# A change to a kernel

A Trainium2 kernel in raw Bass. Each change is traced through the code before it is run; then its result is given, and at the end why.

## The inputs

From the reference program:

~~~python
kernel_name = 'mk_prb_d2_jaxref_r4_bc7f5e'
~~~

The reference program's inputs, by name, type and shape:

~~~text
L0_attn_x: float32 [16, 512, 256]
L0_attn_Wq: float32 [256, 1024]
L0_attn_Wk: float32 [256, 256]
L0_attn_Wv: float32 [256, 256]
L0_attn_Wo: float32 [1024, 256]
L0_attn_polarity_direction: float32 [16]
L0_attn_gtp_gamma: float32 [16]
L0_ffn_g1: float32 [256]
L0_ffn_w_qkv: float32 [256, 768]
L0_ffn_w_o: float32 [256, 256]
L0_ffn_g2: float32 [256]
L0_ffn_w_router: float32 [256, 8]
L0_ffn_w1: float32 [8, 256, 512]
L0_ffn_w2: float32 [8, 512, 256]
L1_attn_w_qkv: float32 [768, 256]
L1_attn_w_out: float32 [256, 256]
L1_attn_b_out: float32 [256]
L1_ffn_W_r: float32 [256, 256]
L1_ffn_W_k: float32 [256, 256]
L1_ffn_W_v: float32 [256, 256]
L1_ffn_mu_r: float32 [256]
L1_ffn_mu_k: float32 [256]
~~~

## The kernel

This version passes the check below. Parts that the changes do not touch are left out, as marked.

~~~python
from contextlib import ExitStack
import concourse.bass as bass
from concourse import mybir
F32 = mybir.dt.float32
BF16 = mybir.dt.bfloat16
F16 = mybir.dt.float16
I32 = mybir.dt.int32
U32 = mybir.dt.uint32
ALU = mybir.AluOpType
ACT = mybir.ActivationFunctionType
AX = mybir.AxisListType
P = 128
B, T, D = 16, 512, 256
NT = T // P
NC = D // P
HS, DS = 16, 16
# ... lines 17 to 30 left out
QUERY = "hhhmml"
KEY = "hmlhmh"
class Room:
    pass
def wait(eng, sem, n):
    if n > 0:
        eng.wait_ge(sem, n)
class Attention:
# ... lines 39 to 52 left out
        self.out_copied = sem(name + "_out_copied")
        self.out_ready = sem(name + "_out_ready")
    def at(self, u):
# ... lines 56 to 58 left out
def pe_attention(pe, nc, A, R, scores, value, between):
    U, H, rows = A.units, A.H, A.rows
    lag = LOOK + 2
    for n in range(U + lag + H):
# ... lines 63 to 66 left out
        if 0 <= q < U // H:
# ... lines 68 to 74 left out
            part = -(-nt // H)
# ... lines 76 to 147 left out
class SmallSetup:
    QUERY = "hhhmml"
    KEY = "hmlhmh"
# ... lines 151 to 171 left out
    def rotate(self, dve, a):
        nc, w = self.nc, self.work[a]
        dve.wait_ge(self.s.product, 4 * a + 4)
        nc.vector.tensor_tensor(w[0], w[0], w[2], ALU.subtract).then_inc(self.s.rot_ready, 1)
        nc.vector.tensor_tensor(w[1], w[1], w[3], ALU.add).then_inc(self.s.rot_ready, 1)
    def high(self, act, a):
        for e in range(2):
            act.wait_ge(self.s.rot_ready, 2 * a + e + 1)
            self.nc.scalar.copy(self.R.parts[2 * a + e][:, 0, :], self.work[a][e]).then_inc(self.s.high_done, 1)
    def rest(self, dve, a):
        for e in range(2):
            dve.wait_ge(self.s.high_done, 2 * a + e + 1)
            self.nc.vector.tensor_tensor(self.work[a][2 + e], self.work[a][e], self.R.parts[2 * a + e][:, 0, :], ALU.subtract).then_inc(self.s.rest_ready, 1)
    def mid(self, act, a):
        for e in range(2):
            act.wait_ge(self.s.rest_ready, 2 * a + e + 1)
            self.nc.scalar.copy(self.R.parts[2 * a + e][:, 1, :], self.work[a][2 + e]).then_inc(self.s.mid_done, 1)
# ... lines 189 to 227 left out
class SmallAttention:
# ... lines 229 to 242 left out
        self.out_copied = sem(name + "_out_copied")
# ... lines 244 to 247 left out
    def at(self, u):
# ... lines 249 to 258 left out
def pe_small_attention(pe, nc, A, R, at_end=None, bank_free=None):
    H = A.H
    for n in range(A.units + SPREAD_LAG + 3):
# ... lines 262 to 293 left out
        if 0 <= q < A.quads:
# ... lines 295 to 300 left out
            part = -(-nt // H)
# ... lines 302 to 365 left out
def pool_small_attention(pool, nc, A, R, between=None):
    for q in range(A.quads):
        m = R.neg_max[:, q * A.H:(q + 1) * A.H]
        rest = R.sums[:, q * A.H:(q + 1) * A.H]
# ... lines 370 to 382 left out
    R.bank = [ps(f"bank{i}", [P, 512], F32) for i in range(8)]
    R.S, R.PT, R.OT, R.SPREAD = R.bank[0:BANKS], R.bank[4:6], R.bank[6], R.bank[7]
# ... lines 385 to 388 left out
    R.sums = sb("sums", [P, 256], F32)
# ... lines 390 to 396 left out
    R.w_qkv = sb("w_qkv", [P, NC, 3 * D], F32)
    R.w_o = sb("w_o", [P, 4, D], F32)
# ... lines 399 to 427 left out
def layer0(nc, a, x1_d, xf_d, gt_d, K):
    ctx = ExitStack()
    with ctx:
        def sb(name, shape, dt):
            return ctx.enter_context(nc.sbuf_tensor("l0_" + name, shape, dt))
        def ps(name, shape, dt):
            return ctx.enter_context(nc.psum_tensor("l0_" + name, shape, dt))
# ... lines 435 to 440 left out
        R.ident, R.ident_b, R.minus_half = K.ident, K.ident_b, K.minus_half
# ... lines 442 to 458 left out
        xnT = sb("xnT", [P, NC, T], F32)
# ... lines 460 to 466 left out
        R.outT = sb("outT", [P, 8, T], F32)
# ... lines 468 to 630 left out
        def sum_up(dve):
            for t in range(NT):
                dve.wait_ge(s.out0_ready, 2 * (t // 2) + 2)
                nc.vector.tensor_tensor(xp[:, t, :], R.bank[6 + t // 2][:, (t % 2) * D:(t % 2 + 1) * D], xp[:, t, :], ALU.add).then_inc(s.sum_ready, 1)
# ... lines 635 to 914 left out
def experts(nc, a, x1_d, xf_d, gt_d, K):
    ctx = ExitStack()
    with ctx:
        def sb(name, shape, dt):
            return ctx.enter_context(nc.sbuf_tensor("moe_" + name, shape, dt))
# ... lines 920 to 924 left out
        bank = [ctx.enter_context(nc.psum_tensor(f"moe_bank{i}", [P, 512], F32)) for i in range(8)]
        ident = K.ident
# ... lines 927 to 936 left out
        before = sb("before", [P, P], F32)
# ... lines 938 to 942 left out
        count = sb("count", [P, 1], F32)
# ... lines 944 to 946 left out
        rest = sb("rest", [P, NT, P], F32)
# ... lines 948 to 969 left out
        counted, totals, turned, spread = sem("counted"), sem("totals"), sem("turned"), sem("spread")
# ... lines 971 to 1186 left out
                    choose(NT * C)
            nc.all_engine_barrier(sems_to_clear=range(lo, hi))
class Ring:
    def __init__(self, banks, ready, free):
# ... lines 1191 to 1208 stand in the diff
    with ctx:
        def sb(name, shape, dt):
            return ctx.enter_context(nc.sbuf_tensor("l1_" + name, shape, dt))
        def ps(name, shape, dt):
            return ctx.enter_context(nc.psum_tensor("l1_" + name, shape, dt))
        numbers = []
        def sem(name):
            v = ctx.enter_context(nc.semaphore("l1_" + name))
            numbers.append(v.num)
            return v
# ... lines 1219 to 1225 stand in the diff
        pts = sb("pts", [P, 2, H, NT, P], F32)
        max_parts = sb("max_parts", [P, 2, P], BF16)
        neg_max = sb("neg_max", [P, 2 * UNITS], F32)
        max_rest = sb("max_rest", [P, 2, H], F32)
        recip = sb("recip", [P, 2, NT * H], F32)
        wide = sb("wide", [P, 2, T], F32)
# ... lines 1232 to 1238 stand in the diff
        w_o = sb("w_o", [P, 4, D], F32)
        w_rkv = sb("w_rkv", [P, 3, NC, D], F32)
        mu = sb("mu", [P, 2, NC], F32)
        one_mu = sb("one_mu", [P, 2, NC], F32)
# ... lines 1243 to 1245 left out
        total = [sb(f"total{k}", [P, NT, D], F32) for k in range(2)]
# ... lines 1247 to 1251 left out
        xnT = sb("xnT", [P, NC, T + 1], F32)
        mixT = sb("mixT", [P, 2, NC, T], F32)
        prevT = sb("prevT", [P, 2, NC, T], F32)
# ... lines 1255 to 1258 left out
        s.scores_ready, s.max_ready, s.split, s.max_turned, s.max_placed, s.t_ready, s.exp_ready, s.pv_ready, s.out_copied = (
            sem(n) for n in ("scores_ready", "max_ready", "split", "max_turned", "max_placed", "t_ready", "exp_ready", "pv_ready", "out_copied"))
        s.w_ready = sem("w_ready")
        W = Ring(bank[6:8], s.w_ready, [sem("w_free0"), sem("w_free1")])
# ... lines 1263 to 1265 left out
        s.rot_ready, s.high_done, s.rest_ready, s.mid_done, s.low_done = (sem(n) for n in ("rot_ready", "high_done", "rest_ready", "mid_done", "low_done"))
        s.stacked = [sem("stacked0"), sem("stacked1")]
        s.prev_ready, s.mix_ready, s.key_done, s.gate_done, s.summed, s.total_ready = (
            sem(n) for n in ("prev_ready", "mix_ready", "key_done", "gate_done", "summed", "total_ready"))
# ... lines 1270 to 1281 stand in the diff
                sp.wait_ge(s.setup, 1)
                v = a["w_out"].rearrange("(g i d) n -> i d g n", g=4, i=4)
                for i in range(4):
                    sp.dma_start(w_o[32 * i:32 * i + DS, :, :], v[i]).then_inc(s.loaded, 16)
                sp.dma_start(w_qkv[:, :, :], a["w_qkv1"].rearrange("(c p) n -> p c n", p=P)).then_inc(s.loaded, 16)
                for k, n in enumerate(("W_r", "W_k", "W_v")):
                    sp.dma_start(w_rkv[:, k, :, :], a[n].rearrange("(c p) n -> p c n", p=P)).then_inc(s.loaded, 16)
# ... lines 1289 to 1295 left out
            def _(pool):
                nc.gpsimd.memset(w_o[:, :, :], 0.0).then_inc(s.setup, 1)
# ... lines 1298 to 1318 left out
        with nc.Block() as block:
            @block.tensor
            def _(pe):
# ... lines 1322 to 1333 left out
                def turned_scores(u):
                    b, g, qt, i = at(u)
# ... lines 1336 to 1343 left out
                def values_of(q):
                    b, g, qt, _ = at(q * H)
                    pe.wait_ge(s.exp_ready, (q + 1) * H)
                    if qt == 0:
                        wait(pe, s.out_copied, q // NT)
                    if q % QUADS == 0:
                        for half in range(2):
                            pe.wait_ge(*W.emptied(("v", b, half)))
                    for j in range(NT):
                        for i in range(H):
# ... lines 1354 to 1433 stand in the diff
                    if 0 <= n < B * UNITS:
                        scores(n)
                    q = n - (H - 1) - TURN
                    if q % H == 0 and 0 <= q < B * UNITS:
                        turn(q // H)
                    u = n - LT
                    if 0 <= u < B * UNITS:
                        turned_scores(u)
                    q = n - LT - PV
                    if q % H == 0 and 0 <= q < B * UNITS:
# ... lines 1444 to 1482 stand in the diff
                    dve.wait_ge(s.scores_ready, n + 1)
                    nc.vector.tensor_reduce(neg_max[:, n % (2 * UNITS):n % (2 * UNITS) + 1], S[n % SB][:, :], AX.X, ALU.max,
                                            negate=True).then_inc(s.max_ready, 1)
                def products(c, k):
# ... lines 1487 to 1490 left out
                    key = ("qk", c, k)
                    dve.wait_ge(s.w_ready, W.count(key))
                    nc.vector.tensor_tensor(w[e][:, :], W.bank(key)[:, :], cos[:, :], ALU.mult)
                    nc.vector.tensor_tensor(w[3 - e][:, :], W.bank(key)[:, :], sin[:, :], ALU.mult).then_inc(W.emptied(key)[0], 1)
                def mix(c, k, d):
                    dve.wait_ge(s.prev_ready, 4 * c + 2 * (1 - k) + d + 1)
                    nc.vector.scalar_tensor_tensor(mixT[:, k, d, :], xnT[:, d, 1:T + 1], mu[:, k, d:d + 1], prevT[:, k, d, :],
                                                   ALU.mult, ALU.add).then_inc(s.mix_ready, 1)
                def reciprocals(b, g):
                    key = ("sums", b, g)
                    dve.wait_ge(s.w_ready, W.count(key))
                    nc.vector.reciprocal(recip[:, g % 2, :], W.bank(key)[:, DS::32]).then_inc(W.emptied(key)[0], 1)
# ... lines 1503 to 1509 stand in the diff
                    dve.wait_ge(s.w_ready, W.count(key))
                    dve.wait_ge(s.total_ready, 2 * b + half + 1)
                    nc.vector.tensor_tensor(to, W.bank(key)[:, :].rearrange("p (t d) -> p t d", t=2), to, ALU.add).then_inc(W.emptied(key)[0], 1)
                def gate_values(c, half):
                    key = ("val", c, half)
                    dve.wait_ge(s.w_ready, W.count(key))
                    dve.wait_ge(s.gate_done, 2 * c + half + 1)
                    g = gate[:, 2 * half:2 * half + 2, :]
                    nc.vector.tensor_tensor(g, W.bank(key)[:, :].rearrange("p (t d) -> p t d", t=2), g, ALU.mult).then_inc(W.emptied(key)[0], 1)
                def statistics(c, t):
                    if t == 0:
                        dve.wait_ge(s.x_loaded[c % 2], 16 * (c // 2 + 1))
                    nc.vector.bn_stats(stats[:, t, :], x[c % 2][:, t, :]).then_inc(s.ln, 1)
# ... lines 1523 to 1529 left out
                def centre(c, t):
                    dve.wait_ge(s.pow_done, c + 1)
                    if t == 0 and c > 0:
                        dve.wait_ge(s.w_ready, W.count(("xT", c - 1, 1)))
                    nc.vector.tensor_scalar(xn[:, t, :], x[c % 2][:, t, :], moments[:, t, 0:1], rstd[:, t:t + 1],
                                            ALU.subtract, ALU.mult).then_inc(s.ln, 1)
                def copy_xT(c):
                    key = ("xT", c, 1)
                    dve.wait_ge(s.w_ready, W.count(key))
                    wait(dve, s.prev_ready, 4 * c)
                    nc.vector.tensor_copy(xnT[:, 1, 1:T + 1], W.bank(key)[:, :]).then_inc(W.emptied(key)[0], 1)
                for n in range(FIRST, LAST):
                    f, r = n // UNITS, n % UNITS
                    c = f + 1
# ... lines 1544 to 1587 stand in the diff
                def place(q):
                    b, g, qt, _ = at(q * H)
                    act.wait_ge(s.max_turned, q + 1)
                    nc.scalar.copy(qs[b % 2][96:128, g * H:(g + 1) * H, qt * P:(qt + 1) * P],
                                   MAXT[96:128, 0:P // 2].bitcast(BF16).unsqueeze(1).to_broadcast([32, H, P])).then_inc(s.max_placed, 1)
                def exponentials(u):
                    q = u // H
                    act.wait_ge(s.t_ready, u + 1)
                    wait(act, s.pv_ready, q - 1)
                    nc.scalar.activation(pts[:, q % 2, u % H, :, :], TB[u % 2][:, :].rearrange("p (j q) -> p j q", j=NT),
# ... lines 1598 to 1606 stand in the diff
                        act.wait_ge(s.stacked[(c - 1) % 2], 16 * 24 * ((c - 1) // 2 + 1))
                    nc.scalar.copy(parts[k][:, 0, :], turned[k // 2][k % 2][:, :]).then_inc(s.high_done, 1)
                def mid(c, k):
                    act.wait_ge(s.rest_ready, 4 * c + k + 1)
                    nc.scalar.copy(parts[k][:, 1, :], turned[k // 2][2 + k % 2][:, :]).then_inc(s.mid_done, 1)
                def copy_v(c, half):
                    key = ("v", c, half)
                    act.wait_ge(s.w_ready, W.count(key))
                    wait(act, s.pv_ready, QUADS * (c - 1))
                    nc.scalar.copy(vpad[c % 2][:, 2 * half:2 * half + 2, :, 0:DS],
                                   W.bank(key)[:, :].rearrange("p (t h d) -> p t h d", t=2, h=HS)).then_inc(W.emptied(key)[0], 1)
                def previous(c, k, d):
                    act.wait_ge(*W.emptied(("xT", c, d)))
                    wait(act, s.key_done, 2 * c)
                    if c > 0:
                        act.wait_ge(s.w_ready, W.count(("val", c - 1, 1)))
                    nc.scalar.activation(prevT[:, k, d, :], xnT[:, d, 0:T], ACT.Copy, scale=one_mu[:, k, d:d + 1]).then_inc(s.prev_ready, 1)
                def relu(c, k):
                    key = ("key", c, k)
                    act.wait_ge(s.w_ready, W.count(key))
                    act.wait_ge(s.mix_ready, 4 * c + 4)
                    nc.scalar.activation(prevT[:, 0, k, :], W.bank(key)[:, :], ACT.Relu).then_inc(W.emptied(key)[0], 1)
                def tanh(c, half):
                    key = ("rec", c, half)
                    act.wait_ge(s.w_ready, W.count(key))
                    wait(act, s.summed, 2 * (c - 1) + 2)
                    nc.scalar.activation(gate[:, 2 * half:2 * half + 2, :], W.bank(key)[:, :].rearrange("p (t d) -> p t d", t=2),
                                         ACT.Tanh, scale=0.5).then_inc(W.emptied(key)[0], 1)
                def copy_xT(c):
                    key = ("xT", c, 0)
                    act.wait_ge(s.w_ready, W.count(key))
                    wait(act, s.mix_ready, 4 * c)
                    nc.scalar.copy(xnT[:, 0, 1:T + 1], W.bank(key)[:, :]).then_inc(W.emptied(key)[0], 1)
                for n in range(FIRST, LAST):
                    f, r = n // UNITS, n % UNITS
                    c = f + 1
                    q = n - (H - 1) - TURN
                    if q % H == 0 and 0 <= q < B * UNITS:
                        place(q // H)
                    u = n - LT
                    if 0 <= u < B * UNITS:
                        exponentials(u)
                    if there(f - 1) and r == 13:
                        copy_out(f - 1, 3)
# ... lines 1651 to 1673 stand in the diff
                def split(q):
                    b = q // QUADS
                    k = (b % 2) * UNITS + q % QUADS * H
                    m = neg_max[:, k:k + H]
                    rest = max_rest[:, q % 2, :]
                    to = max_parts[:, q % 2, 96:96 + 3 * H].rearrange("p (i n) -> p n i", n=3)
                    pool.wait_ge(s.max_ready, (q + 1) * H)
                    wait(pool, s.max_turned, q - 1)
                    nc.gpsimd.tensor_copy(to[:, 0, :], m).then_inc(s.split, 1)
                    pool.wait_ge(s.split, 4 * q + 1)
                    nc.gpsimd.tensor_tensor(rest, m, to[:, 0, :], ALU.subtract).then_inc(s.split, 1)
                    pool.wait_ge(s.split, 4 * q + 2)
                    nc.gpsimd.tensor_copy(to[:, 1, :], rest).then_inc(s.split, 1)
                    pool.wait_ge(s.split, 4 * q + 3)
                    nc.gpsimd.tensor_tensor(to[:, 2, :], rest, to[:, 1, :], ALU.subtract).then_inc(s.split, 1)
                def rotate(c, a2):
                    w = turned[a2]
                    for e in range(2):
                        pool.wait_ge(*W.emptied(("qk", c, 2 * a2 + e)))
                    nc.gpsimd.tensor_tensor(w[0][:, :], w[0][:, :], w[2][:, :], ALU.subtract).then_inc(s.rot_ready, 1)
                    nc.gpsimd.tensor_tensor(w[1][:, :], w[1][:, :], w[3][:, :], ALU.add).then_inc(s.rot_ready, 1)
                def rest(c, a2):
                    w = turned[a2]
                    for e in range(2):
                        pool.wait_ge(s.high_done, 4 * c + 2 * a2 + e + 1)
                        nc.gpsimd.tensor_tensor(w[2 + e][:, :], w[e][:, :], parts[2 * a2 + e][:, 0, :], ALU.subtract).then_inc(s.rest_ready, 1)
# ... lines 1700 to 1704 left out
                def widen(b, g):
                    pool.wait_ge(*W.emptied(("sums", b, g)))
                    nc.gpsimd.tensor_copy(wide[:, g % 2, :].rearrange("p (u d) -> p u d", d=32),
                                          recip[:, g % 2, :].unsqueeze(2).to_broadcast([P, NT * H, 32])).then_inc(s.widened, 1)
                def square(c, k):
                    pool.wait_ge(*W.emptied(("key", c, k)))
                    nc.gpsimd.tensor_tensor(prevT[:, 1, k, :], prevT[:, 0, k, :], prevT[:, 0, k, :], ALU.mult).then_inc(s.key_done, 1)
                def sigmoid(c, half):
                    g = gate[:, 2 * half:2 * half + 2, :]
                    pool.wait_ge(*W.emptied(("rec", c, half)))
                    nc.gpsimd.tensor_scalar(g, g, 0.5, 0.5, ALU.mult, ALU.add).then_inc(s.gate_done, 1)
                def sum_up(c, half):
                    to = total[c % 2][:, 2 * half:2 * half + 2, :]
                    pool.wait_ge(*W.emptied(("val", c, half)))
                    if c > 1:
                        pool.wait_ge(s.stored[c % 2], 16 * (c // 2))
                    nc.gpsimd.tensor_tensor(to, gate[:, 2 * half:2 * half + 2, :], x[c % 2][:, 2 * half:2 * half + 2, :], ALU.add).then_inc(s.summed, 1)
                def add_bias(c, half):
                    to = total[c % 2][:, 2 * half:2 * half + 2, :]
                    pool.wait_ge(s.summed, 2 * c + half + 1)
                    nc.gpsimd.tensor_tensor(to, to, b_out[:, :].unsqueeze(1).to_broadcast([P, 2, D]), ALU.add).then_inc(s.total_ready, 1)
                for n in range(FIRST, LAST):
                    f, r = n // UNITS, n % UNITS
                    c = f + 1
                    q = n - (H - 1)
# ... lines 1730 to 1763 stand in the diff
            def _(sp):
                def load_x(c):
                    wait(sp, s.summed, 2 * (c - 1))
                    sp.dma_start(x[c % 2][:, :, :], x1_d[c * T:(c + 1) * T, :].rearrange("(t p) d -> p t d", p=P)).then_inc(s.x_loaded[c % 2], 16)
                def stack(c, part, side):
                    done = (s.high_done, s.mid_done, s.low_done)[part]
                    to, order = ((qs, QUERY), (ks, KEY))[side]
                    for e in range(2):
                        sp.wait_ge(done, 4 * c + 2 * side + e + 1)
                        for slot in range(6):
                            if order[slot] == "hml"[part]:
                                row = DS * slot + DS // 2 * e
                                sp.dma_start(to[c % 2][row:row + DS // 2, :, :], parts[2 * side + e][:, part, :]).then_inc(s.stacked[c % 2], 16)
                def store(b):
                    for half in range(2):
                        sp.wait_ge(*W.emptied(("out", b, half)))
                    sp.dma_start(out_d[b:b + 1].rearrange("b (t p) d -> p (b t) d", p=P), total[b % 2][:, :, :]).then_inc(s.stored[b % 2], 16)
# ... lines 1781 to 1793 stand in the diff
                sp.wait_ge(s.stored[1], 16 * (B // 2))
def two_layers(nc, a, out_d):
    x1_d = nc.dram_tensor("x1", (B * T + CAP, D), F32).ap()
    xf_d = nc.dram_tensor("xf", (B, T, D), F32).ap()
    gt_d = nc.dram_tensor("gt", (E, B * T), F32).ap()
    ctx = ExitStack()
    with ctx:
        ident = ctx.enter_context(nc.sbuf_tensor("ident", [P, P], F32))
# ... lines 1802 to 1807 left out
        K = Room()
        K.gathered, K.added = gathered, added
        K.ident, K.ident_b, K.scratch, K.minus_half = ident, ident_b, scratch, minus_half
        with nc.Block() as block:
            @block.gpsimd
            def _(pool):
                nc.gpsimd.memset(minus_half[:, :], -0.5)
                nc.gpsimd.memset(ident[:, :], 0.0).then_inc(made, 1)
# ... lines 1816 to 1846 left out
def pairs_apart(w, interleaved):
    import numpy as np
    qk = w[:, 0:2 * D]
    if interleaved:
        qk = qk.reshape(D, 2, HS, DS // 2, 2).transpose(0, 1, 4, 3, 2)
    else:
        qk = qk.reshape(D, 2, HS, 2, DS // 2).transpose(0, 1, 3, 4, 2)
# ... lines 1854 to 1884 left out
~~~

## The check

Each version is built for the chip and then run in the instruction-level simulator with its race detector on. The run must end, and the outputs must be finite and agree with the reference within bounds. A version can fail by a data race, a semaphore race, a deadlock, NaN or inf, wrong values, a read of memory that it has not written, or a refusal by the build. The simulator fills memory that was never written with NaN and refuses most reads of bytes that still belong to an earlier tile. The race detector takes semaphore waits and drains, with what follows from them, as order. Queue order serves between TensorE's matmuls and transposes, except in the row-tile case below; on another engine it does not order a compute instruction's write after an earlier compute instruction's read, whatever the distance. It also counts as data races, when nothing orders them, two engines on one PSUM bank and 32-partition quadrant, reads included; two matmuls from different row tiles of one tiling mode into one bank and quadrant; and two Pool instructions in which different Q7 cores both read or both write the same 16 partitions, the cores being counted from each operand's start partition. A wait on an engine's compute instruction covers its earlier compute instructions. Most reads of SBUF or PSUM bytes last written under another tensor's name are refused, padding included.

## Change 1, to the kernel above

~~~diff
--- before.py
+++ after.py
@@ -1191,18 +1191,21 @@
         self.banks, self.ready, self.free = banks, ready, free
         self.filled = [0] * len(banks)
         self.total = 0
-        self.at = {}
+        self.at, self.order = {}, {}
     def take(self, key, k):
-        self.at[key] = (k, self.filled[k], self.total)
+        self.at[key] = (k, self.filled[k])
         self.filled[k] += 1
+        return self.banks[k], self.free[k], self.filled[k] - 1
+    def full(self, key, last):
         self.total += 1
-        return self.banks[k], self.free[k], self.filled[k] - 1
+        self.order[key] = self.total
+        last.then_inc(self.ready, 1)
     def bank(self, key):
         return self.banks[self.at[key][0]]
     def count(self, key):
-        return self.at[key][2] + 1
+        return self.order[key]
     def emptied(self, key):
-        k, n, _ = self.at[key]
+        k, n = self.at[key]
         return self.free[k], n + 1
 def layer1(nc, a, x1_d, out_d, K):
     ctx = ExitStack()
@@ -1219,7 +1222,8 @@
         H, QUADS = 4, HS * NT // 4
         UNITS = HS * NT
         SB = 2
-        TURN, LT, PV = 3, 11, 5
+        TURN, LT, PV = 4, 11, 5
+        OUT_RING = 5
         ident, ident_b, minus_half = K.ident, K.ident_b, K.minus_half
         bank = [ps(f"bank{i}", [P, 512], F32) for i in range(8)]
         S, TB, OT, MAXT = bank[0:2], bank[2:4], bank[4], bank[5]
@@ -1232,7 +1236,7 @@
         vpad = [sb(f"vpad{k}", [P, NT, HS, 32], F32) for k in range(2)]
         qs = [sb(f"qs{k}", [P, HS, T], BF16) for k in range(2)]
         ks = [sb(f"ks{k}", [P, HS, T], BF16) for k in range(2)]
-        outT = sb("outT", [P, 4, T], F32)
+        outT = sb("outT", [P, OUT_RING, T], F32)
         cos = sb("cos", [P, T], F32)
         sin = sb("sin", [P, T], F32)
         w_qkv = sb("w_qkv", [P, NC, 3 * D], F32)
@@ -1270,12 +1274,14 @@
         s.widened = sem("widened")
         s.stored = [sem("stored0"), sem("stored1")]
         lo, hi = K.sem_range(numbers)
-        FIRST, LAST = -2 * UNITS, B * UNITS + 32
+        FIRST, LAST = -2 * UNITS, B * UNITS + 40
         LN_STEPS = 3 * NT + 1
         def at(u):
             return u // UNITS, u % UNITS // (NT * H), u // H % NT, u % H
         def there(c):
             return 0 <= c < B
+        def out_at(b, g):
+            return (4 * b + g) % OUT_RING
         with nc.Block() as block:
             @block.sync
             def _(sp):
@@ -1354,80 +1360,89 @@
                             m = nc.tensor.matmul(OT[32 * i:32 * (i + 1), qt * P:(qt + 1) * P], vpad[b % 2][:, j, g * H + i, :], pts[:, q % 2, i, j, :],
                                                  start=j == 0, stop=j == NT - 1)
                     m.then_inc(s.pv_ready, 1)
-                def fill_xT(c, half):
+                def fill_xT(c, half, k):
                     pe.wait_ge(s.ln, LN_STEPS * (c + 1))
-                    to, free, n = W.take(("xT", c, half), pe_next())
+                    to, free, n = W.take(("xT", c, half), k)
                     wait(pe, free, n)
                     for t in range(NT):
                         m = nc.tensor.transpose(to[:, t * P:(t + 1) * P], xn[:, t, half * P:(half + 1) * P], ident[:, :])
-                    m.then_inc(s.w_ready, 1)
-                def fill_qk(c, k):
-                    if k == 0:
-                        for d in range(NC):
-                            pe.wait_ge(*W.emptied(("xT", c, d)))
-                    to, free, n = W.take(("qk", c, k), pe_next())
-                    wait(pe, free, n)
+                    W.full(("xT", c, half), m)
+                def fill_qk(c, j, d, k):
+                    if d == 0:
+                        if j == 0:
+                            for half in range(NC):
+                                pe.wait_ge(*W.emptied(("xT", c, half)))
+                        _, free, n = W.take(("qk", c, j), k)
+                        wait(pe, free, n)
+                    m = nc.tensor.matmul(W.bank(("qk", c, j))[:, :], w_qkv[:, d, j * P:(j + 1) * P], xnT[:, d, 1:T + 1], start=d == 0, stop=d == NC - 1)
+                    if d == NC - 1:
+                        W.full(("qk", c, j), m)
+                def fill_v(c, t, k):
+                    key = ("v", c, t // 2)
+                    if t % 2 == 0:
+                        _, free, n = W.take(key, k)
+                        wait(pe, free, n)
                     for d in range(NC):
-                        m = nc.tensor.matmul(to[:, :], w_qkv[:, d, k * P:(k + 1) * P], xnT[:, d, 1:T + 1], start=d == 0, stop=d == NC - 1)
-                    m.then_inc(s.w_ready, 1)
-                def fill_v(c, half):
-                    to, free, n = W.take(("v", c, half), pe_next())
-                    wait(pe, free, n)
-                    for t in (2 * half, 2 * half + 1):
-                        for d in range(NC):
-                            m = nc.tensor.matmul(to[:, (t % 2) * D:(t % 2 + 1) * D], xnT[:, d, 1 + t * P:1 + (t + 1) * P], w_qkv[:, d, 2 * D:3 * D],
-                                                 start=d == 0, stop=d == NC - 1)
-                    m.then_inc(s.w_ready, 1)
-                def fill_key(c, k):
-                    pe.wait_ge(s.mix_ready, 4 * c + 2)
-                    to, free, n = W.take(("key", c, k), pe_next())
-                    wait(pe, free, n)
+                        m = nc.tensor.matmul(W.bank(key)[:, (t % 2) * D:(t % 2 + 1) * D], xnT[:, d, 1 + t * P:1 + (t + 1) * P], w_qkv[:, d, 2 * D:3 * D],
+                                             start=d == 0, stop=d == NC - 1)
+                    if t % 2:
+                        W.full(key, m)
+                def fill_key(c, j, d, k):
+                    key = ("key", c, j)
+                    if d == 0:
+                        pe.wait_ge(s.mix_ready, 4 * c + 2)
+                        _, free, n = W.take(key, k)
+                        wait(pe, free, n)
+                    m = nc.tensor.matmul(W.bank(key)[:, :], w_rkv[:, 1, d, j * P:(j + 1) * P], mixT[:, 1, d, :], start=d == 0, stop=d == NC - 1)
+                    if d == NC - 1:
+                        W.full(key, m)
+                def fill_rec(c, t, k):
+                    key = ("rec", c, t // 2)
+                    if t % 2 == 0:
+                        pe.wait_ge(s.mix_ready, 4 * c + 4)
+                        _, free, n = W.take(key, k)
+                        wait(pe, free, n)
                     for d in range(NC):
-                        m = nc.tensor.matmul(to[:, :], w_rkv[:, 1, d, k * P:(k + 1) * P], mixT[:, 1, d, :], start=d == 0, stop=d == NC - 1)
-                    m.then_inc(s.w_ready, 1)
-                def fill_rec(c, half):
-                    pe.wait_ge(s.mix_ready, 4 * c + 4)
-                    to, free, n = W.take(("rec", c, half), pe_next())
-                    wait(pe, free, n)
-                    for t in (2 * half, 2 * half + 1):
-                        for d in range(NC):
-                            m = nc.tensor.matmul(to[:, (t % 2) * D:(t % 2 + 1) * D], mixT[:, 0, d, t * P:(t + 1) * P], w_rkv[:, 0, d, :],
-                                                 start=d == 0, stop=d == NC - 1)
-                    m.then_inc(s.w_ready, 1)
-                def fill_val(c, half):
-                    pe.wait_ge(s.key_done, 2 * c + 2)
-                    to, free, n = W.take(("val", c, half), pe_next())
-                    wait(pe, free, n)
-                    for t in (2 * half, 2 * half + 1):
-                        for d in range(NC):
-                            m = nc.tensor.matmul(to[:, (t % 2) * D:(t % 2 + 1) * D], prevT[:, 1, d, t * P:(t + 1) * P], w_rkv[:, 2, d, :],
-                                                 start=d == 0, stop=d == NC - 1)
-                    m.then_inc(s.w_ready, 1)
-                def fill_sums(b, g):
+                        m = nc.tensor.matmul(W.bank(key)[:, (t % 2) * D:(t % 2 + 1) * D], mixT[:, 0, d, t * P:(t + 1) * P], w_rkv[:, 0, d, :],
+                                             start=d == 0, stop=d == NC - 1)
+                    if t % 2:
+                        W.full(key, m)
+                def fill_val(c, t, k):
+                    key = ("val", c, t // 2)
+                    if t % 2 == 0:
+                        pe.wait_ge(s.key_done, 2 * c + 2)
+                        _, free, n = W.take(key, k)
+                        wait(pe, free, n)
+                    for d in range(NC):
+                        m = nc.tensor.matmul(W.bank(key)[:, (t % 2) * D:(t % 2 + 1) * D], prevT[:, 1, d, t * P:(t + 1) * P], w_rkv[:, 2, d, :],
+                                             start=d == 0, stop=d == NC - 1)
+                    if t % 2:
+                        W.full(key, m)
+                def fill_sums(b, g, k):
                     pe.wait_ge(s.out_copied, NT * b + g + 1)
-                    to, free, n = W.take(("sums", b, g), pe_next())
+                    to, free, n = W.take(("sums", b, g), k)
                     wait(pe, free, n)
                     for t in range(NT):
-                        m = nc.tensor.transpose(to[:, t * P:(t + 1) * P], outT[:, g, t * P:(t + 1) * P], ident[:, :])
-                    m.then_inc(s.w_ready, 1)
-                def fill_spread(b, g):
+                        m = nc.tensor.transpose(to[:, t * P:(t + 1) * P], outT[:, out_at(b, g), t * P:(t + 1) * P], ident[:, :])
+                    W.full(("sums", b, g), m)
+                def fill_spread(b, g, k):
                     pe.wait_ge(s.widened, NT * b + g + 1)
-                    to, free, n = W.take(("spread", b, g), pe_next())
+                    to, free, n = W.take(("spread", b, g), k)
                     wait(pe, free, n)
                     for t in range(NT):
                         m = nc.tensor.transpose(to[:, t * P:(t + 1) * P], wide[:, g % 2, t * P:(t + 1) * P], ident[:, :])
-                    m.then_inc(s.w_ready, 1)
-                def fill_out(b, half):
-                    for g in range(4):
-                        pe.wait_ge(*W.emptied(("spread", b, g)))
-                    to, free, n = W.take(("out", b, half), pe_next())
-                    wait(pe, free, n)
-                    for t in (2 * half, 2 * half + 1):
+                    W.full(("spread", b, g), m)
+                def fill_out(b, t, side, k):
+                    key = ("out", b, t // 2)
+                    if t % 2 == 0 and side == 0:
                         for g in range(4):
-                            m = nc.tensor.matmul(to[:, (t % 2) * D:(t % 2 + 1) * D], outT[:, g, t * P:(t + 1) * P], w_o[:, g, :], start=g == 0, stop=g == 3)
-                    m.then_inc(s.w_ready, 1)
-                def pe_next():
-                    return W.total % 2
+                            pe.wait_ge(*W.emptied(("spread", b, g)))
+                        _, free, n = W.take(key, k)
+                        wait(pe, free, n)
+                    for g in (2 * side, 2 * side + 1):
+                        m = nc.tensor.matmul(W.bank(key)[:, (t % 2) * D:(t % 2 + 1) * D], outT[:, out_at(b, g), t * P:(t + 1) * P], w_o[:, g, :], start=g == 0, stop=g == 3)
+                    if t % 2 and side:
+                        W.full(key, m)
                 for n in range(FIRST, LAST):
                     f, r = n // UNITS, n % UNITS
                     c = f + 1
@@ -1444,39 +1459,57 @@
                         values_of(q // H)
                     if there(f - 1):
                         if r == 2:
-                            fill_spread(f - 1, 2)
-                        if r == 15:
-                            fill_sums(f - 1, 3)
+                            fill_spread(f - 1, 2, 0)
+                        if r == 14:
+                            fill_sums(f - 1, 3, 1)
                         if r == 18:
-                            fill_spread(f - 1, 3)
-                        if r in (20, 22):
-                            fill_out(f - 1, (r - 20) // 2)
+                            fill_spread(f - 1, 3, 1)
+                        if r in (23, 26):
+                            fill_out(f - 1, (r - 23) // 3, 0, 0)
+                        if r in (25, 27):
+                            fill_out(f - 1, (r - 25) // 2, 1, 0)
+                        if r in (29, 33):
+                            fill_out(f - 1, 2 + (r - 29) // 4, 0, 1)
+                        if r in (31, 35):
+                            fill_out(f - 1, 2 + (r - 31) // 4, 1, 1)
                     if there(f):
-                        if r in (31, 47, 63):
-                            fill_sums(f, (r - 31) // 16)
-                        if r in (34, 50):
-                            fill_spread(f, (r - 34) // 16)
+                        if r == 30:
+                            fill_sums(f, 0, 0)
+                        if r == 34:
+                            fill_spread(f, 0, 0)
+                        if r == 46:
+                            fill_sums(f, 1, 0)
+                        if r == 50:
+                            fill_spread(f, 1, 1)
+                        if r == 62:
+                            fill_sums(f, 2, 0)
                     if there(c):
-                        if r == 0:
-                            fill_qk(c, 0)
-                        if r == 4:
-                            fill_qk(c, 1)
-                        if r == 6:
-                            fill_qk(c, 2)
-                        if r == 8:
-                            fill_qk(c, 3)
-                        if r in (12, 14):
-                            fill_v(c, (r - 12) // 2)
-                        if r in (24, 26):
-                            fill_key(c, (r - 24) // 2)
-                        if r == 28:
-                            fill_rec(c, 0)
-                        if r == 36:
-                            fill_rec(c, 1)
-                        if r in (40, 43):
-                            fill_val(c, (r - 40) // 3)
-                    if there(c + 1) and r in (53, 56):
-                        fill_xT(c + 1, (r - 53) // 3)
+                        if r in (1, 3):
+                            fill_qk(c, 0, (r - 1) // 2, 1)
+                        if r in (5, 6):
+                            fill_qk(c, 1, r - 5, 0)
+                        if r in (9, 10):
+                            fill_qk(c, 2, r - 9, 1)
+                        if r in (11, 13):
+                            fill_qk(c, 3, (r - 11) // 2, 0)
+                        if r in (17, 19):
+                            fill_v(c, (r - 17) // 2, 0)
+                        if r in (21, 22):
+                            fill_v(c, r - 19, 1)
+                        if r in (37, 38):
+                            fill_key(c, 0, r - 37, 0)
+                        if r in (39, 41):
+                            fill_key(c, 1, (r - 39) // 2, 1)
+                        if r in (42, 43):
+                            fill_rec(c, r - 42, 0)
+                        if r in (45, 47):
+                            fill_rec(c, 2 + (r - 45) // 2, 1)
+                        if r in (49, 51):
+                            fill_val(c, (r - 49) // 2, 0)
+                        if r in (53, 54):
+                            fill_val(c, r - 51, 1)
+                    if there(c + 1) and r in (57, 58):
+                        fill_xT(c + 1, r - 57, r - 57)
             @block.vector
             def _(dve):
                 def row_max(n):
@@ -1503,7 +1536,7 @@
                 def normalize(b, g):
                     key = ("spread", b, g)
                     dve.wait_ge(s.w_ready, W.count(key))
-                    nc.vector.tensor_tensor(outT[:, g, :], outT[:, g, :], W.bank(key)[:, :], ALU.mult).then_inc(W.emptied(key)[0], 1)
+                    nc.vector.tensor_tensor(outT[:, out_at(b, g), :], outT[:, out_at(b, g), :], W.bank(key)[:, :], ALU.mult).then_inc(W.emptied(key)[0], 1)
                 def add_out(b, half):
                     key = ("out", b, half)
                     to = total[b % 2][:, 2 * half:2 * half + 2, :]
@@ -1544,44 +1577,42 @@
                     if 0 <= n < B * UNITS:
                         row_max(n)
                     if there(f - 1):
-                        if r == 0:
-                            reciprocals(f - 1, 2)
                         if r == 3:
                             normalize(f - 1, 2)
-                        if r == 16:
+                        if r == 15:
                             reciprocals(f - 1, 3)
                         if r == 19:
                             normalize(f - 1, 3)
-                        if r in (21, 23):
-                            add_out(f - 1, (r - 21) // 2)
+                        if r in (28, 36):
+                            add_out(f - 1, (r - 28) // 8)
                     if there(f):
-                        if r in (32, 48):
-                            reciprocals(f, (r - 32) // 16)
+                        if r in (31, 47, 63):
+                            reciprocals(f, (r - 31) // 16)
                         if r in (35, 51):
                             normalize(f, (r - 35) // 16)
                     if there(c):
-                        if r == 1:
+                        if r == 4:
                             products(c, 0)
-                        if r == 5:
+                        if r == 7:
                             products(c, 1)
-                        if r == 7:
+                        if r == 11:
                             products(c, 2)
-                        if r == 9:
+                        if r == 14:
                             products(c, 3)
-                        if r in (10, 11):
-                            mix(c, 1, r - 10)
-                        if r in (12, 13):
-                            mix(c, 0, r - 12)
-                        if r in (41, 44):
-                            gate_values(c, (r - 41) // 3)
+                        if r in (21, 23):
+                            mix(c, 1, (r - 21) // 2)
+                        if r in (25, 27):
+                            mix(c, 0, (r - 25) // 2)
+                        if r in (52, 55):
+                            gate_values(c, (r - 52) // 3)
                     if there(c + 1):
-                        if 24 < r < 29:
-                            statistics(c + 1, r - 25)
-                        if r == 29:
+                        if r in (29, 30, 32, 33):
+                            statistics(c + 1, (29, 30, 32, 33).index(r))
+                        if r == 37:
                             variance(c + 1)
-                        if 35 < r < 40:
-                            centre(c + 1, r - 36)
-                        if r == 57:
+                        if r in (40, 41, 43, 44):
+                            centre(c + 1, (40, 41, 43, 44).index(r))
+                        if r == 59:
                             copy_xT(c + 1)
             @block.scalar
             def _(act):
@@ -1598,9 +1629,9 @@
                                          ACT.Exp, scale=DS ** -0.5).then_inc(s.exp_ready, 1)
                 def copy_out(b, g):
                     act.wait_ge(s.pv_ready, QUADS * b + NT * (g + 1))
-                    if b > 0:
-                        act.wait_ge(s.w_ready, W.count(("out", b - 1, 1)))
-                    nc.scalar.copy(outT[:, g, :], OT[:, :]).then_inc(s.out_copied, 1)
+                    if 4 * b + g >= OUT_RING:
+                        act.wait_ge(s.w_ready, W.count(("out", (4 * b + g - OUT_RING) // 4, 1)))
+                    nc.scalar.copy(outT[:, out_at(b, g), :], OT[:, :]).then_inc(s.out_copied, 1)
                 def high(c, k):
                     act.wait_ge(s.rot_ready, 4 * c + k + 1)
                     if k == 0 and c > 0:
@@ -1651,23 +1682,25 @@
                     if there(f) and r in (29, 45, 61):
                         copy_out(f, (r - 29) // 16)
                     if there(c):
-                        if 1 < r < 6:
-                            previous(c, 1 - (r - 2) // 2, r % 2)
-                        if r in (8, 9):
-                            high(c, r - 8)
+                        if r in (4, 6, 8, 10):
+                            previous(c, 1 - (r - 4) // 4, (r - 4) // 2 % 2)
                         if r in (11, 12):
-                            high(c, r - 9)
-                        if r in (14, 16):
-                            copy_v(c, (r - 14) // 2)
-                        if r in (15, 17):
-                            mid(c, (r - 15) // 2)
-                        if r in (18, 19):
+                            high(c, r - 11)
+                        if r in (16, 17):
                             mid(c, r - 16)
-                        if r in (25, 27):
-                            relu(c, (r - 25) // 2)
-                        if r in (30, 37):
-                            tanh(c, (r - 30) // 7)
-                    if there(c + 1) and r == 54:
+                        if r == 20:
+                            copy_v(c, 0)
+                        if r in (21, 22):
+                            high(c, r - 19)
+                        if r == 23:
+                            copy_v(c, 1)
+                        if r in (25, 26):
+                            mid(c, r - 23)
+                        if r in (39, 42):
+                            relu(c, (r - 39) // 3)
+                        if r in (44, 48):
+                            tanh(c, (r - 44) // 4)
+                    if there(c + 1) and r == 58:
                         copy_xT(c + 1)
             @block.gpsimd
             def _(pool):
@@ -1730,34 +1763,34 @@
                     if q % H == 0 and 0 <= q < B * UNITS:
                         split(q // H)
                     if there(f - 1):
-                        if r == 1:
+                        if r == 0:
                             widen(f - 1, 2)
+                        if r == 16:
+                            widen(f - 1, 3)
+                    if there(f) and r in (32, 48):
+                        widen(f, (r - 32) // 16)
+                    if there(c):
+                        if r == 8:
+                            rotate(c, 0)
+                        if r == 13:
+                            rest(c, 0)
                         if r == 17:
-                            widen(f - 1, 3)
-                    if there(f) and r in (33, 49):
-                        widen(f, (r - 33) // 16)
-                    if there(c):
-                        if r == 6:
-                            rotate(c, 0)
-                        if r == 10:
                             rotate(c, 1)
-                        if r == 12:
-                            rest(c, 0)
-                        if r == 14:
-                            rest(c, 1)
                         if r == 18:
                             low(c, 0)
-                        if r == 20:
+                        if r == 23:
+                            rest(c, 1)
+                        if r == 27:
                             low(c, 1)
-                        if r in (26, 28):
-                            square(c, (r - 26) // 2)
-                        if r in (32, 38):
-                            sigmoid(c, (r - 32) // 6)
-                        if r in (45, 47):
-                            sum_up(c, (r - 45) // 2)
-                        if r in (49, 50):
-                            add_bias(c, r - 49)
-                    if there(c + 1) and r == 30:
+                        if r in (40, 43):
+                            square(c, (r - 40) // 3)
+                        if r in (45, 49):
+                            sigmoid(c, (r - 45) // 4)
+                        if r in (53, 56):
+                            sum_up(c, (r - 53) // 3)
+                        if r in (54, 57):
+                            add_bias(c, (r - 54) // 3)
+                    if there(c + 1) and r == 38:
                         pool.wait_ge(s.ln, LN_STEPS * (c + 1) + 2 * NT + 1)
                         nc.gpsimd.tensor_tensor(rstd[:, :], var[:, :], minus_half[:, :], ALU.pow).then_inc(s.pow_done, 1)
             @block.sync
@@ -1781,13 +1814,13 @@
                 load_x(0)
                 for f in range(-1, B + 1):
                     c = f + 1
+                    if there(c + 1):
+                        load_x(c + 1)
                     if there(c):
                         wait(sp, s.t_ready, UNITS * (c - 1))
-                        for part in range(3):
-                            for side in range(2):
+                        for side in range(2):
+                            for part in range(3):
                                 stack(c, part, side)
-                    if there(c + 1):
-                        load_x(c + 1)
                     if there(f - 1):
                         store(f - 1)
                 sp.wait_ge(s.stored[0], 16 * (B // 2))
~~~

### Trace

1. Hunks in order.
 - `Ring`: `take` books a bank, `full` gives the order number and increments `w_ready`; `count` and `emptied` follow.
 - `TURN` 3→4, new `OUT_RING = 5`.
 - `outT` has 5 slots instead of 4.
 - `LAST` +40, `out_at`.
 - PE fills are split into pieces with an explicit ring bank k (bank[6:8]).
 - PE schedule by r.
 - DVE, ACT, Pool schedules moved; `normalize` and `copy_out` use `out_at`, and `copy_out` has a new wait.
 - SP: `load_x` first, `stack` loops side outside part.

2. `Ring`. `w_ready` is incremented only by PE at `full`, in the order that `self.total` counts. The Trainium skill's TensorE page says matmuls start and complete in program order, so a wait for `order[key]` covers that fill. `free[k]` is incremented once per emptying, and each take of a bank waits for the previous emptying, so increments from DVE and ACT on one `free` cannot interchange.

3. Could a bank be taken while another fill holds it open? One period, as r:bank, is:
 - qk0 1–3:1, spread2 2:0, qk1 5–6:0, qk2 9–10:1, qk3 11–13:0;
 - sums3 14:1, v0 17–19:0, spread3 18:1, v1 21–22:1;
 - out0 23–27:0, out1 29–35:1, sums0 30:0, spread0 34:0;
 - key0 37–38:0, key1 39–41:1, rec0 42–43:0, rec1 45–47:1, sums1 46:0;
 - val0 49–51:0, spread1 50:1, val1 53–54:1, xT0 57:0, xT1 58:1, sums2 62:0.
 
 No range overlaps another of its bank. The pieces of `fill_out` run t0 side 0 (23), t0 side 1 (25), t1 side 0 (26), t1 side 1 (27): the t1 start comes after the t0 stop, so clearing the bank's bits destroys no open sum. For t2/t3 the order is 29, 31, 33, 35. Likewise each v, rec and val piece finishes its own d loop.

4. Does every emptying come before the next take, or is there a cycle?
 - Bank 1: copy_xT DVE 59 → qk0 65 (next r=1); products0 at 4 → qk2 9; products2 11 → sums3 14; reciprocals 15 → spread3 18; normalize 19 → v1 21; copy_v 23 → out1 29; add_out 36 → key1 39; relu 42 → rec1 45; tanh 48 → spread1 50; normalize 51 → val1 53; gate_values 55 → xT1 58.
 - Bank 0: recip 63 → spread2 at 2; normalize 3 → qk1 5; products1 7 → qk3 11; products3 14 → v0 17; copy_v 20 → out0 23; add_out 28 → sums0 30; reciprocals 31 → spread0 34; normalize 35 → key0 37; relu 39 → rec0 42; tanh 44 → sums1 46; reciprocals 47 → val0 49; gate_values 52 → xT0 57; copy_xT ACT 58 → sums2 62.
 
 Every consumer's r is above the r of the `full` it waits for, so the ring waits form no cycle.

5. Other cross waits. `copy_out(f-1, 3)` at r=13 needs quad 15, which `values_of` issues at r=12; those at 29, 45 and 61 need pieces at 28, 44 and 60. Widen is at 32, 48, 0 and 16, each after its reciprocal and before its spread. The chain previous 4, 6, 8, 10 gives (k,d) = (1,0),(1,1),(0,0),(0,1), which is the order `mix` counts. Mix is done at 27, key starts at 37. Squares 40 and 43 precede val at 49. Sigmoid 45 and 49 precede gate_values 52 and 55, then sum_up 53 and 56, add_bias 54 and 57. Variance 37, pow 38, centre 40: in order.

6. Rotation chain: rotate0 8 after products1 at 7; high 11, 12; rest0 13; mid 16, 17; low0 18; rotate1 17 after products3 at 14; high 21, 22; rest1 23; mid 25, 26; low1 27. Counts keep the order k = 0..3, so `4 * c + k + 1` still names the right instruction. The waits in front of `products` and inside `low` are left out.

7. `stack` side by side: `high_done` for side 1 is reached only after side 0's low, and SP now asks in that order. There are 24 DMAs either way, so `16 * 24` holds. The `k == 0` wait in `high` stands before all four parts of the next c.

8. `load_x(c + 1)` first: it waits for `summed` 2c, that is `sum_up(c - 1)` at r=56 of f=c-2. That sum needs store(c-3), which SP issued an iteration earlier. No cycle. The overwritten x was last used by c-1's own sum, whose chain of waits also covers the centre reads.

9. `outT` ring. For index i = 4b+g, the slot's earlier holder is i-5, and `copy_out` waits for out of `(i - 5) // 4`, half 1. (1,0)=4: slot 4, fresh. (1,1)=5: waits out(0,1), full at r=35 of f=1, while the copy is at 45. (2,0)=8: holder 3, out(0,1), long done. (15,3)=63: holder 58, b=14. Is out half 1 enough for normalize's write? `fill_out` waited for emptied spread 0..3, so normalize precedes it. All readers are covered.

10. mixT, prevT and xnT overwrites: `previous(c)` waits val(c-1,1), which follows key and rec on PE, and `mix` waits `prev_ready`. DVE's `copy_xT` waits the xT fill, which PE issues after rec's wait for `mix_ready` 4c+4, so the DVE mix reads are ordered too. `wide` and `recip` slots: sums(g+2) follows spread(g) on PE, so their waits carry it.

11. TURN=4: split of quad q at n=4q+3, turn and place at 4q+7, first turned score at 4q+11. Split's `max_turned` q-1 is met at 4q-1. The bodies of `turn` and the scores are partly left out, but the order stays feasible. LAST: the final add_out is at r=36 of f=B, and the loop reaches 39.

12. Space: growth is 512*4 = 2048 bytes per partition. Several tensors are left out (x, parts, turned, gate, b_out, scratch); a total cannot be formed. The large printed ones, with vpad 16384 and qs plus ks 65536, leave it fairly tight, so a build refusal remains a small risk.

13. No printed line yields a fault. The riskiest new access is `copy_out` into the five-slot `outT`, closed by `act.wait_ge(s.w_ready, W.count(("out", (4 * b + g - OUT_RING) // 4, 1)))`. The forecast is a pass, with the residue in the unseen space total and left-out waits.

Verdict before the run: it passes the check (chance of passing: 86 in 100).

### Result

The version passed the check. It also gave the right result on a Trainium2 chip.

## Why change 1 passed

A near version deadlocked:

~~~text
DeadlockException: Deadlock detected!
simulate(): machine quiescent with 5 timeline(s) still parked — deadlock:
  The program has branches, so an instruction said to be still to come may never run.
  Core 0: SP is stuck at I-31521 (DMACopy, kernel.py:1813): l1_w_free1 (Sem214) is 175 and must be >= 176. Everything found on this core that adds to it has run; DVE I-23103 (TensorTensor, kernel.py:1539) is the last in program order.
  Core 0: ACT is stuck at I-31530 (EventSemaphore, just after kernel.py:1634): barrier_Pool_Activation_PE_DVE_SP_release (Sem97) is 0 and must be >= 1. PL I-31539 (EventSemaphore) would add 4, but comes 1 instruction after I-31538, where PL is stuck.
[cut]
~~~

From that version to this one:

~~~diff
--- before.py
+++ after.py
@@ -1275,5 +1275,5 @@
         s.stored = [sem("stored0"), sem("stored1")]
         lo, hi = K.sem_range(numbers)
-        FIRST, LAST = -2 * UNITS, B * UNITS + 32
+        FIRST, LAST = -2 * UNITS, B * UNITS + 40
         LN_STEPS = 3 * NT + 1
         def at(u):
~~~

The easiest place to break was the tail of the program. This change moves the last work of a batch to later steps. `fill_out` now runs at `r in (29, 33)` and `r in (31, 35)`, and `add_out` at `if r in (28, 36):`. For the last batch, b = 15, these steps lie at f = B, so the loop must reach `B * UNITS + 36`. `LAST = B * UNITS + 40` gives r = 0 to 39, which keeps it right.

The near version differs only in `+ 32`, so its loops stop at r = 31. The fills at 33 and 35 and `add_out(15, 1)` at 36 are never emitted. `store(15)` still waits on `W.emptied(("out", 15, 1))`, because the `take` at r = 29 had booked the bank.

Bank 1 is taken 11 times a batch (qk0, qk2, sums3, spread3, v1, out1, key1, rec1, spread1, val1, xT1). Over 16 batches that is 176 emptyings. The message shows `l1_w_free1` at 175 with 176 needed, and names a DVE TensorTensor as the last adder; that is likely `normalize(15, 3)` at r = 19. The rule comes from the code: a wait for n needs increments that add up to at least n.

The trace in hindsight. The forecast was right. Step 11 decided it: the last `add_out` is at r = 36 of f = B and "the loop reaches 39". Step 4's order of takes and emptyings also agrees with the 176 in the near run's message.

Step 7 is false where it says "`high_done` for side 1 is reached only after side 0's low". `high(c, 2)` and `high(c, 3)` wait for `rot_ready`, and Pool issues `rotate(c, 1)` at r = 17, ahead of `low(c, 0)` at r = 18. SP's order is still free of a cycle, since its waits come from instructions that do not wait for it within that batch.

The pass settles the space doubt of step 12 and the left-out waits of steps 6 and 11 for this build.

To carry over. When a change moves steps of a software-pipelined loop later, compare the largest offset used by any engine for the last batch with the loop's end, and check that every semaphore count awaited outside the loop is still emitted.
